# A change to a kernel

A Trainium2 kernel in raw Bass. Each change is traced through the code before it is run; then its result is given, and at the end why.

## The inputs

From the reference program:

~~~python
kernel_name = 'mk_decoder_postln_d1_seqx_r8_25d5a0'
~~~

The reference program's inputs, by name, type and shape:

~~~text
x: float32 [32, 128, 128]
ctx_1024: float32 [32, 128, 128]
L0_attn_Wq: float32 [128, 128]
L0_attn_bq: float32 [128]
L0_attn_Wk: float32 [128, 128]
L0_attn_bk: float32 [128]
L0_attn_Wv: float32 [128, 128]
L0_attn_bv: float32 [128]
L0_xattn_Wq: float32 [128, 128]
L0_xattn_Wk: float32 [128, 128]
L0_xattn_Wv: float32 [128, 128]
L0_xattn_Wo: float32 [128, 128]
L0_ffn_gate_w: float32 [8, 128]
L0_ffn_gate_b: float32 [8]
L0_ffn_w1: float32 [8, 128, 256]
L0_ffn_b1: float32 [8, 256]
L0_ffn_w2: float32 [8, 256, 128]
L0_ffn_b2: float32 [8, 128]
~~~

## The kernel

This version passes the check below. Parts that the changes do not touch are left out, as marked.

~~~python
import concourse.bass as bass
from concourse import mybir
from contextlib import ExitStack
F32 = mybir.dt.float32
BF16 = mybir.dt.bfloat16
F32R = mybir.dt.float32r
ALU = mybir.AluOpType
ACT = mybir.ActivationFunctionType
AX = mybir.AxisListType.X
P = 128
EPS = 1e-5
MASKED = -1e30
LOWEST = -3e38
def decoder_layer(nc, x, x_t, ctx_t, w_qkv, b_qkv, xwq_t, xwk_t, xwv_t, xwo_t, gate_t, gate_b, w1, b1, w2, b2, out):
    NB, S, D = x.shape
    E, _, HID = w1.shape
    GB = 2
    T = GB * S
    NG = NB // GB
    NH, DH = 16, 8
    NJ = NH // 2
    QUADS = NH // 4
    UNITS = GB * QUADS
    LAG = 2
    SCALE = float(DH) ** -0.5
    NHB = HID // P
    K_OUT = 32
    Q_PART = [0, 0, 0, 1, 1, 2]
    K_PART = [0, 1, 2, 0, 1, 0]
    TERMS = len(Q_PART)
    PAIR = 2 * DH
    M_ROW = TERMS * PAIR
    NMR = NJ * GB
    N_FILLS = 9
    assert D == P and S == P and NHB == 2 and M_ROW + 6 <= P
    with ExitStack() as ctx:
        def sb(name, shape, dt=F32):
            return ctx.enter_context(nc.sbuf_tensor(name, shape, dt))
        def sem(name):
            return ctx.enter_context(nc.semaphore(name))
# ... lines 41 to 60 left out
        gate_s = sb("gate_s", [P, P])
# ... lines 62 to 91 left out
        nm_p = sb("nm_p", [P, 2, 3, NMR], BF16)
        mT = sb("mT", [2 * 3 * NMR, S], BF16)
# ... lines 94 to 100 left out
        x2T = sb("x2T", [P, T])
        x2_hi = sb("x2_hi", [P, T], F32R)
        x2_lo = sb("x2_lo", [P, T], F32R)
        lg = sb("lg", [P, GB, 2 * E])
# ... lines 105 to 122 left out
        W = [ctx.enter_context(nc.psum_tensor(f"W{n}", [P, 512], F32)) for n in range(5)]
        HB = [ctx.enter_context(nc.psum_tensor(f"HB{n}", [P, 512], F32)) for n in range(2)]
        YB = ctx.enter_context(nc.psum_tensor("YB", [P, 512], F32))
# ... lines 126 to 136 left out
        p1_done, p2_done, exp_done, oT_done, onT_done, mT_done = (sem(n) for n in ("p1_done", "p2_done", "exp_done", "oT_done", "onT_done", "mT_done"))
        x2T_done, x2_hi_done, eg_done, gT_done, h_done = (sem(n) for n in ("x2T_done", "x2_hi_done", "eg_done", "gT_done", "h_done"))
        nmax_done, rs1_done, kn_done, kv_done, gh_done, r1_done, x1_done = (
            sem(n) for n in ("nmax_done", "rs1_done", "kn_done", "kv_done", "gh_done", "r1_done", "x1_done"))
        vaug_done, rest_done, p3_done, q_zb_done, nm_done, nm_step = (
            sem(n) for n in ("vaug_done", "rest_done", "p3_done", "q_zb_done", "nm_done", "nm_step"))
        rden_done, on_done, r2_done, x2_done, x2_lo_done = (sem(n) for n in ("rden_done", "on_done", "r2_done", "x2_done", "x2_lo_done"))
        lg_done, top_step, sum_step, gates_done, acc0_done = (sem(n) for n in ("lg_done", "top_step", "sum_step", "gates_done", "acc0_done"))
        acc_done, o_done = sem("acc_done"), sem("o_done")
# ... lines 146 to 149 left out
        rstd_done = [sem(f"rstd{n}_done") for n in range(3)]
        def wait(eng, s, value):
            if not (isinstance(value, int) and value <= 0):
                eng.wait_ge(s, value)
        def hold(eng, s, value):
            at_least = value if isinstance(value, int) else eng.snap(eng.to_reg(value))
            eng.wait_ge(consts_ready, 1)
            eng.wait_ge(s, at_least)
        def waits(eng, *pairs):
            known = [(s, v if isinstance(v, int) else eng.snap(eng.to_reg(v))) for s, v in pairs]
            for s, v in known:
                wait(eng, s, v)
        def turn(t, par, do):
            def run(step, back, *more):
                if not isinstance(t, int) or 0 <= t - back < NG:
                    do(step, t - back, (par + back) % 2, *more)
            run("project", 0)
            run("score_maxima", 1, 0)
            run("score_maxima", 1, 1)
            run("transpose_x2", 2)
            run("score_maxima", 1, 2)
            run("load_next", -1)
            run("score_maxima", 1, 3)
            run("gate_logits", 2)
            run("hidden", 2, 0)
            run("score_maxima", 1, 4)
            run("top_two", 2)
            run("hidden", 2, 1)
            run("score_maxima", 1, 5)
            run("weigh", 2)
            run("score_maxima", 1, 6)
            run("gates", 2)
            run("score_maxima", 1, 7)
            run("normalise_k", 0)
            run("split_maxima", 1)
            run("transpose_gates", 2)
            run("landmarks", 0)
            run("gate_bias", 2)
            run("send_maxima", 1)
            run("expert_out", 2, 0)
            run("key_products", 0)
            run("project_k", 0)
            run("hidden", 2, 2)
            run("combine_products", 0)
            run("expert_out", 2, 1)
            run("self_output", 0)
            run("load_next_x", -1)
            run("split_k", 0)
            run("hidden", 2, 3)
            run("attend", 1, 0)
            run("attend", 1, 1)
            run("expert_out", 2, 2)
            run("norm_x1", 0)
            run("attend", 1, 2)
            run("hidden", 2, 4)
            run("attend", 1, 3)
            run("expert_out", 2, 3)
            run("transpose_x1", 0)
            run("attend", 1, 4)
            run("hidden", 2, 5)
            run("project_q", 0)
            run("attend", 1, 5)
            run("expert_out", 2, 4)
            run("split_q", 0)
            run("attend", 1, 6)
            run("hidden", 2, 6)
            run("normalise", 1, 0)
            run("attend", 1, 7)
            run("expert_out", 2, 5)
            run("transpose_on", 1, 0)
            run("attend", 1, 8)
            run("norm_out", 3)
            run("cross_output", 1, 0)
            run("attend", 1, 9)
            run("spread_q", 0)
            run("hidden", 2, 7)
            run("normalise", 1, 1)
            run("expert_out", 2, 6)
            run("transpose_on", 1, 1)
            run("project_v", 0)
            run("cross_output", 1, 1)
            run("expert_out", 2, 7)
            run("norm_x2", 1)
        LOOP = (3, NG - 1)
        def pipeline(eng, do):
            for t in range(LOOP[0]):
                turn(t, t % 2, do)
            with eng.Fori(LOOP[0], LOOP[1] - 1, 2) as t:
                turn(t, LOOP[0] % 2, do)
                turn(t + 1, (LOOP[0] + 1) % 2, do)
            for t in range(LOOP[1], NG + 3):
                turn(t, t % 2, do)
        assert (LOOP[1] - LOOP[0]) % 2 == 0
        block = ctx.enter_context(nc.Block())
        @block.sync
        def _(sp):
            def load_tokens_t(g):
                wait(sp, qkv_ps, g * GB)
                sp.dma_start(xT_s[:, :], x_t[:, bass.ds(g * T, T)]).then_inc(xT_in, 16)
            def load_tokens(g):
                wait(sp, r1_done, g * GB)
                sp.dma_start(x_s[:, :, :], x[bass.ds(g * GB, GB), :, :].rearrange("b s d -> s b d")).then_inc(x_in, 16)
            def load_context(g):
                waits(sp, (v_ps, g), (kq_ps, 2 * g))
                sp.dma_start(cT_s[:, :], ctx_t[:, bass.ds(g * T, T)]).then_inc(cT_in, 16)
            def do(step, g, par, *more):
                if step == "send_maxima":
                    sp.wait_ge(mT_done, g + 1)
                    for n in range(2):
                        sp.dma_start(q_zb[M_ROW + 3 * n:M_ROW + 3 * n + 3, n, :, :, :].rearrange("p j b s -> p (j b s)"),
                                     mT[3 * NMR * n:3 * NMR * (n + 1), :]).then_inc(m_in, 16)
                elif step == "load_next" and not (isinstance(g, int) and g == 0):
                    load_tokens_t(g)
                elif step == "load_next_x" and not (isinstance(g, int) and g == 0):
                    load_tokens(g)
                elif step in ("split_k", "split_q"):
                    q = step == "split_q"
                    if q:
                        waits(sp, (q_zb_done, 2 * g), (p1_done, 2 * g + 2))
                    else:
                        waits(sp, (st_ps, UNITS * (g - 1)), (p1_done, 2 * g + 1))
                    for part, done in ((0, None), (1, p2_done), (2, p3_done)):
                        if done:
                            sp.wait_ge(done, 2 * g + 1 + q)
                        for n in range(TERMS):
                            rows = slice(PAIR * n, PAIR * n + PAIR)
                            if (Q_PART if q else K_PART)[n] == part:
                                dst = q_dn[rows, :, :, :] if q else k_dn[rows, par, :, :, :]
                                sp.dma_start(dst.rearrange("d j b s -> d j (b s)"), parts[:, q, part, :]).then_inc(q_in if q else k_in, 16)
                elif step == "project_v" and not (isinstance(g, int) and g == NG - 1):
                    load_context(g + 1)
# ... lines 281 to 288 left out
            sp.wait_ge(dve_set, 3)
            sp.dma_start(gate_s[:, 0:E], gate_t).then_inc(expert_w_in, 16)
            sp.dma_start(b2_s[0:E, :], b2).then_inc(expert_w_in, 16)
            sp.dma_start(b1_s[:, :, :], b1).then_inc(expert_w_in, 16)
# ... lines 293 to 297 left out
        def _(pool):
# ... lines 299 to 321 left out
            pool.affine_select(out=par_tmp[:, :], in_=par_tmp[:, :], compare_op=ALU.is_ge, fill=0.0,
                               base=DH - 1, pattern=[[PAIR, P // PAIR]], channel_multiplier=-1).then_inc(const_step, 1)
            def inverse_deviation(g, n):
                pool.wait_ge(mv_done[n], g + 1)
                pool.tensor_tensor(veps[n][:, :], mv[n][:, :, 1], eps_s[:, :], ALU.add).then_inc(veps_done[n], 1)
                pool.wait_ge(veps_done[n], g + 1)
                pool.tensor_tensor(rstd[n][:, :], veps[n][:, :], mhalf[:, :], ALU.pow).then_inc(rstd_done[n], 1)
            def do(step, g, par, *more):
                if step == "self_output":
                    inverse_deviation(g, 0)
                elif step == "attend":
                    for u in [more[0] - 1] if 1 <= more[0] <= UNITS else []:
                        hold(pool, exp_done, UNITS * g + u + 1)
                        pool.affine_select(out=at[:, u % 3, :, :], in_=at[:, u % 3, :, :], compare_op=ALU.is_ge, fill=0.0,
                                           base=0, pattern=[[0, 4], [1, S]], channel_multiplier=-1).then_inc(sel_done, 1)
                elif step == "norm_x2":
                    inverse_deviation(g, 1)
                elif step == "norm_out":
                    inverse_deviation(g, 2)
                    hold(pool, o_done, GB * (g + 1))
                    pool.dma_start(out[bass.ds(g * GB, GB), :, :].rearrange("b s d -> s b d"), o_s[:, :, :]).then_inc(gateb_in_stores, 16)
            pipeline(pool, do)
            pool.wait_ge(gateb_in_stores, 16 * (NG + 1))
        @block.scalar
        def _(act):
            def do(step, g, par, *more):
# ... lines 348 to 352 left out
                elif step == "project":
                    for b in range(GB):
                        act.wait_ge(nmax_done, GB * g + b + 1)
                        if b == 0:
                            wait(act, eqT_ps, g)
                            wait(act, kv_done, GB * g)
                            wait(act, x1_done, GB * g)
                        for n in range(2):
                            act.activation(eqk[:, b, n, :], W[4 - b][:, n * D:n * D + D], ACT.Exp, bias=nmax1[:, b, n:n + 1],
                                           accum_out=sum1[:, b, n:n + 1]).then_inc(e_done, 1)
                elif step == "transpose_gates":
                    act.wait_ge(gT_ps, g + 1)
                    act.activation(gT[:, :, :], W[2][:, 0:T].rearrange("p (b s) -> p b s", b=GB), ACT.Copy).then_inc(gT_done, 1)
                elif step == "weigh":
                    act.wait_ge(top_step, 7 * g + 6)
                    act.activation(eg[:, :, :], lsh[:, :, :], ACT.Exp).then_inc(eg_done, 1)
                elif step == "landmarks":
                    act.wait_ge(eqT_ps, g + 1)
                    act.activation(eqT[:, :], W[0][:, 0:T], ACT.Copy).then_inc(eqT_done, 1)
                    act.wait_ge(mk_ps, g + 1)
                    act.activation(mkkv[:, :, 0, :], W[1][:, 0:T].rearrange("p (b d) -> p b d", b=GB), ACT.Copy).then_inc(mk_done, 1)
                elif step == "send_maxima":
                    act.wait_ge(mT_ps, g + 1)
                    act.activation(mT[:, :], W[2][0:2 * 3 * NMR, 0:S // 2].bitcast(BF16), ACT.Copy).then_inc(mT_done, 1)
                elif step == "key_products":
                    act.wait_ge(gh_ps, g + 1)
                    act.activation(gh[:, :, :, :], W[0][:, :].rearrange("p (b n d) -> p b n d", b=GB, n=2), ACT.Copy).then_inc(gh_done, 1)
                elif step == "combine_products":
                    act.wait_ge(r_ps, g + 1)
                    act.activation(r_s[:, :, :], W[1][:, 0:T].rearrange("p (b d) -> p b d", b=GB), ACT.Copy).then_inc(r_done, 1)
                elif step == "transpose_x1":
                    act.wait_ge(x1T_ps, g + 1)
                    act.activation(x1T[:, :], W[4][:, 0:T], ACT.Copy).then_inc(x1T_done, 1)
                elif step in ("split_k", "split_q"):
                    q = step == "split_q"
                    act.wait_ge(kq_ps, 2 * g + 1 + q)
                    wait(act, q_in if q else k_in, 16 * TERMS * g)
                    act.activation(parts[:, q, 0, :], W[4][:, T * q:T * q + T], ACT.Copy).then_inc(p1_done, 1)
                    act.wait_ge(rest_done, 2 * g + 1 + q)
                    act.activation(parts[:, q, 1, :], rest[:, q, :], ACT.Copy).then_inc(p2_done, 1)
                elif step == "attend":
                    for u in more if more[0] < UNITS else []:
                        act.wait_ge(st_ps, UNITS * g + u + 1)
                        wait(act, av_ps, UNITS * g + u - 2)
                        act.activation(at[:, u % 3, :, :], W[u % 2][:, :].rearrange("p (h s) -> p h s", h=4),
                                       ACT.Exp, scale=SCALE).then_inc(exp_done, 1)
                elif step == "normalise":
                    for b in more:
                        act.wait_ge(av_ps, UNITS * g + QUADS * (b + 1))
                        act.activation(oT[:, b, :, :], W[2 + b][:, :].rearrange("p (c s) -> p c s", c=QUADS), ACT.Copy).then_inc(oT_done, 1)
                elif step == "transpose_on":
                    for b in more:
                        act.wait_ge(onT_ps, GB * g + b + 1)
                        act.activation(onT[:, b, :], W[2 + b][:, 0:S], ACT.Copy).then_inc(onT_done, 1)
                elif step == "project_v":
                    act.wait_ge(v_ps, g + 1)
                    act.activation(vaug[:, :, :, 0:DH], W[0][:, 0:T].rearrange("p (b h d) -> p b h d", b=GB, h=NH), ACT.Copy).then_inc(vaug_done, 1)
                elif step == "transpose_x2":
                    act.wait_ge(x2T_ps, g + 1)
                    act.activation(x2_hi[:, :], W[2][:, 0:T], ACT.Copy).then_inc(x2_hi_done, 1)
                    act.activation(x2T[:, :], W[2][:, 0:T], ACT.Copy).then_inc(x2T_done, 1)
            act.wait_ge(consts_ready, 1)
            act.wait_ge(expert_w_in, 16 * 5)
            act.activation(w1_hi[:, :, :], w1_s[:, :, :], ACT.Copy).then_inc(w1_hi_done, 1)
            pipeline(act, do)
        @block.tensor
        def _(pe):
            mm = nc.tensor.matmul
            def do(step, g, par, *more):
                first = isinstance(g, int) and g == 0
                if step == "gate_logits":
                    pe.wait_ge(x2T_done, g + 1)
                    pe.wait_ge(x2_lo_done, g + 1)
                    for b in range(GB):
                        last = mm(W[2][:, b * P:b * P + P], x2T[:, b * S:b * S + S], gate_s[:, :], start=True, stop=True)
                    last.then_inc(lg_ps, 1)
                elif step == "hidden":
                    e = more[0]
                    if e == 0:
                        pe.wait_ge(x2_hi_done, g + 1)
                    if e >= 2:
                        pe.wait_ge(h_done, NHB * (E * g + e - 1))
                    for n in range(NHB):
                        block_n = slice(n * P, n * P + P)
                        for w, v in ((w1_lo, x2_hi), (w1_hi, x2_lo), (w1_hi, x2_hi)):
                            last = mm(HB[e % 2][:, n * T:n * T + T], w[:, e, block_n], v[:, :], start=(w is w1_lo), stop=(w is w1_hi and v is x2_hi))
                    last.then_inc(h_ps, 1)
                elif step == "expert_out":
                    e = more[0]
                    pe.wait_ge(h_done, NHB * (E * g + e + 1))
                    wait(pe, acc_done, GB * (E * g + e))
                    for b in range(GB):
                        for n in range(NHB):
                            last = mm(YB[:, b * D:b * D + D], hs[:, e % 2, n, b * S:b * S + S], w2_s[:, e, n, :],
                                      start=(n == 0), stop=(n == NHB - 1))
                    last.then_inc(ye_ps, 1)
                elif step == "project":
                    pe.wait_ge(xT_in, 16 * (g + 1))
                    if first:
                        pe.wait_ge(attn_w_in, 16)
                        pe.wait_ge(bias_ready, 1)
                        pe.wait_ge(consts_ready, 1)
                    wait(pe, rest_done, 2 * g)
                    wait(pe, r2_done, GB * (g - 1))
                    for b in range(GB):
                        mm(W[4 - b][:, 0:3 * D], xT_s[:, b * S:b * S + S], wqkv_s[:, :], start=True, stop=False)
                        mm(W[4 - b][:, 0:3 * D], ones_b[:, :], bias_m[:, :], start=False, stop=True).then_inc(qkv_ps, 1)
                elif step == "score_maxima":
                    if more[0] == 0:
                        pe.wait_ge(k_in, 16 * TERMS * (g + 1))
                        pe.wait_ge(q_zb_done, 2 * (g + 1))
                        pe.wait_ge(vaug_done, g + 1)
                        wait(pe, exp_done, UNITS * g)
                    for u in more:
                        b, quad = u // QUADS, u % QUADS
# ... lines 468 to 485 left out
                elif step == "landmarks":
                    pe.wait_ge(e_done, 2 * GB * (g + 1))
                    wait(pe, nm_done, UNITS * g)
                    for b in range(GB):
                        last = nc.tensor.transpose(W[0][:, b * S:b * S + S], eqk[:, b, 0, :], ident[:, :])
                    last.then_inc(eqT_ps, 1)
                    pe.wait_ge(kn_done, GB * (g + 1))
                    mm(W[1][:, 0:T], pairs[:, :], kn[:, :, :], start=True, stop=True).then_inc(mk_ps, 1)
                elif step == "send_maxima":
                    pe.wait_ge(nm_step, 4 * (g + 1))
                    wait(pe, acc0_done, g)
                    nc.tensor.transpose(W[2][0:2 * 3 * NMR, 0:S // 2].bitcast(BF16), nm_p[:, :, :, :].rearrange("p n k r -> p (n k r)"),
                                        ident_b[:, :]).then_inc(mT_ps, 1)
                elif step == "key_products":
                    pe.wait_ge(mk_done, g + 1)
                    pe.wait_ge(eqT_done, g + 1)
                    pe.wait_ge(kv_done, GB * (g + 1))
                    for b in range(GB):
                        last = mm(W[0][:, b * 2 * D:(b + 1) * 2 * D], kn[:, b, :], mkkv[:, b, :, :], start=True, stop=True)
                    last.then_inc(gh_ps, 1)
                elif step == "combine_products":
# ... lines 507 to 510 left out
                elif step == "self_output":
                    pe.wait_ge(r_done, g + 1)
                    wait(pe, mT_done, g)
                    for b in range(GB):
                        last = mm(W[2][:, b * D:b * D + D], eqT[:, b * S:b * S + S], r_s[:, b, :], start=True, stop=True)
                    last.then_inc(attn_ps, 1)
                elif step == "project_k":
                    pe.wait_ge(cT_in, 16 * (g + 1))
                    pe.wait_ge(kv_done, GB * (g + 1))
                    if first:
                        pe.wait_ge(xattn_w_in, 64)
                    mm(W[4][:, 0:T], xwk_s[:, :], cT_s[:, :], start=True, stop=True).then_inc(kq_ps, 1)
                elif step == "transpose_x1":
                    pe.wait_ge(rest_done, 2 * g + 1)
# ... lines 525 to 528 left out
                elif step == "project_q":
                    pe.wait_ge(x1T_done, g + 1)
                    mm(W[4][:, T:2 * T], xwq_s[:, :], x1T[:, :], start=True, stop=True).then_inc(kq_ps, 1)
                elif step == "attend":
                    if more[0] == 0:
# ... lines 534 to 557 left out
                elif step == "project_v":
                    wait(pe, exp_done, UNITS * g)
                    for b in range(GB):
                        last = mm(W[0][:, b * D:b * D + D], cT_s[:, b * S:b * S + S], xwv_s[:, :], start=True, stop=True)
# ... lines 562 to 568 left out
                elif step == "transpose_on":
                    for b in more:
                        pe.wait_ge(on_done, GB * g + b + 1)
                        nc.tensor.transpose(W[2 + b][:, 0:S], on[:, b, :], ident[:, :]).then_inc(onT_ps, 1)
                elif step == "cross_output":
                    for b in more:
                        pe.wait_ge(onT_done, GB * g + b + 1)
                        mm(W[2 + b][:, D:2 * D], onT[:, b, :], xwo_s[:, :], start=True, stop=True).then_inc(y_ps, 1)
                elif step == "transpose_x2":
                    pe.wait_ge(x2_done, GB * (g + 1))
# ... lines 579 to 586 left out
        def _(dve):
# ... lines 588 to 600 left out
            dve.wait_ge(bias_step, 1)
            dve.tensor_tensor(bias_r[:, :], bias_bc[:, :], bias_p[:, 0, :], ALU.subtract).then_inc(bias_step, 1)
            dve.wait_ge(bias_step, 2)
            dve.tensor_copy(bias_p[:, 1, :], bias_r[:, :]).then_inc(bias_step, 1)
            dve.wait_ge(bias_step, 3)
            dve.tensor_tensor(bias_p[:, 2, :], bias_r[:, :], bias_p[:, 1, :], ALU.subtract).then_inc(bias_step, 1)
            dve.tensor_scalar(bias_t[:, 0, :], bias_p[:, 0, :], ident[:, 0:1], None, ALU.mult).then_inc(bias_step, 1)
            dve.wait_ge(bias_step, 5)
# ... lines 609 to 611 left out
            def moments(g, n, src):
                for b in range(GB):
                    last = dve.bn_stats(stats[n][:, b, :], src[:, b, :])
                last.then_inc(stats_done[n], 1)
                hold(dve, stats_done[n], g + 1)
                for b in range(GB):
                    last = dve.bn_aggr(mv[n][:, b, :], stats[n][:, b, :])
                last.then_inc(mv_done[n], 1)
            def norm(g, n, src, dst, done):
                dve.wait_ge(rstd_done[n], g + 1)
                for b in range(GB):
                    dve.tensor_scalar(dst[:, b, :], src[:, b, :], mv[n][:, b, 0:1], rstd[n][:, b:b + 1], ALU.subtract, ALU.mult).then_inc(done, 1)
            def do(step, g, par, *more):
                if step == "gate_logits":
                    dve.wait_ge(lg_ps, g + 1)
                    dve.tensor_tensor(lg[:, :, 0:E], W[2][:, 0:T].rearrange("p (b e) -> p b e", b=GB)[:, :, 0:E],
                                      gateb_s[:, :].unsqueeze(1).broadcast_to([P, GB, E]), ALU.add).then_inc(lg_done, 1)
                    hold(dve, lg_done, g + 1)
                    for b in range(GB):
                        dve.max(top[:, b, :], lg[:, b, 0:E]).then_inc(top_step, 1)
                    dve.wait_ge(top_step, 7 * g + 2)
                    dve.tensor_copy(two[:, :, 0:2], top[:, :, 0:2]).then_inc(top_step, 1)
                    dve.tensor_tensor(lsh[:, :, :], lg[:, :, 0:E], top[:, :, 0:1].broadcast_to([P, GB, E]), ALU.subtract).then_inc(top_step, 1)
                elif step == "top_two":
                    hold(dve, top_step, 7 * g + 4)
                    for b in range(GB):
                        dve.match_replace(rep[:, b, :], two[:, b, :], lg[:, b, :], LOWEST).then_inc(top_step, 1)
                    dve.wait_ge(top_step, 7 * g + 6)
                    dve.tensor_tensor(chosen[:, :, :], lg[:, :, 0:E], rep[:, :, 0:E], ALU.not_equal).then_inc(top_step, 1)
                elif step == "weigh":
                    dve.wait_ge(eg_done, g + 1)
# ... lines 643 to 647 left out
                elif step == "gates":
                    dve.wait_ge(sum_step, 3 * g + 3)
                    dve.tensor_tensor(gates[:, :, 0:E], gmul[:, :, :], grec[:, :].unsqueeze(2).broadcast_to([P, GB, E]), ALU.mult).then_inc(gates_done, 1)
                elif step == "gate_bias":
                    dve.wait_ge(b2_ps, g + 1)
                    dve.tensor_tensor(acc[:, par, :, :], W[2][:, T:2 * T].rearrange("p (b d) -> p b d", b=GB), x2[:, :, :], ALU.add).then_inc(acc0_done, 1)
                elif step == "expert_out":
                    e = more[0]
                    dve.wait_ge(ye_ps, E * g + e + 1)
                    for b in range(GB):
                        if e:
                            dve.wait_ge(acc_done, GB * (E * g + e - 1) + b + 1)
                        else:
                            dve.wait_ge(acc0_done, g + 1)
                        dve.scalar_tensor_tensor(acc[:, par, b, :], YB[:, b * D:b * D + D], gates[:, b, e:e + 1], acc[:, par, b, :],
                                                 ALU.mult, ALU.add).then_inc(acc_done, 1)
                elif step == "norm_x1":
                    norm(g, 0, r1, x1[:, par, :, :], x1_done)
                elif step == "norm_x2":
                    dve.wait_ge(r2_done, GB * (g + 1))
                    moments(g, 1, r2)
                    norm(g, 1, r2, x2, x2_done)
                    if isinstance(g, int) and g == 0:
                        dve.wait_ge(w1_hi_done, 1)
                        dve.tensor_tensor(w1_lo[:, :, :], w1_s[:, :, :], w1_hi[:, :, :].bitcast(F32), ALU.subtract).then_inc(w1_lo_done, 1)
                elif step == "norm_out":
                    dve.wait_ge(acc_done, GB * E * (g + 1))
                    moments(g, 2, acc[:, par, :, :])
                    dve.wait_ge(gateb_in_stores, 16 * (g + 1))
                    norm(g, 2, acc[:, par, :, :], o_s, o_done)
                elif step == "project":
                    for b in range(GB):
                        dve.wait_ge(qkv_ps, GB * g + b + 1)
                        wait(dve, e_done, 2 * GB * g)
                        dve.tensor_reduce(nmax1[:, b, :], W[4 - b][:, 0:2 * D].rearrange("p (n d) -> p n d", n=2), AX, ALU.max,
                                          negate=True).then_inc(nmax_done, 1)
                elif step == "spread_q":
                    dve.wait_ge(q_in, 16 * TERMS * (g + 1))
                    wait(dve, st_ps, UNITS * g)
                    for n in range(2):
                        dve.tensor_scalar(q_zb[:, n, :, :, :], q_dn[:, :, :, :], parity[:, n:n + 1], None, ALU.mult).then_inc(q_zb_done, 1)
                elif step == "score_maxima":
                    for u in more:
                        b, quad = u // QUADS, u % QUADS
                        dve.wait_ge(s_ps, UNITS * g + u + 1)
                        dve.tensor_reduce(nm[:, :, 2 * quad:2 * quad + 2, b], W[u % 2][:, :].rearrange("p (j r s) -> p r j s", j=2, r=2), AX,
                                          ALU.max, negate=True).then_inc(nm_done, 1)
                elif step == "split_maxima":
                    dve.wait_ge(nm_done, UNITS * (g + 1))
                    wait(dve, mT_ps, g)
                    src = nm[:, :, :, :].rearrange("p n j b -> p n (j b)")
                    res = nm_r[:, :, :, :].rearrange("p n j b -> p n (j b)")
                    dve.tensor_copy(nm_p[:, :, 0, :], src).then_inc(nm_step, 1)
                    dve.wait_ge(nm_step, 4 * g + 1)
                    dve.tensor_tensor(res, src, nm_p[:, :, 0, :], ALU.subtract).then_inc(nm_step, 1)
                    dve.wait_ge(nm_step, 4 * g + 2)
                    dve.tensor_copy(nm_p[:, :, 1, :], res).then_inc(nm_step, 1)
                    dve.wait_ge(nm_step, 4 * g + 3)
                    dve.tensor_tensor(nm_p[:, :, 2, :], res, nm_p[:, :, 1, :], ALU.subtract).then_inc(nm_step, 1)
                elif step == "normalise_k":
                    for b in range(GB):
# ... lines 709 to 712 left out
                    for b in range(GB):
                        dve.scalar_tensor_tensor(mkkv[:, b, 1, :], eqk[:, b, 1, :], rs1[:, b, 1:2], W[4 - b][:, 2 * D:3 * D],
                                                 ALU.mult, ALU.mult).then_inc(kv_done, 1)
                elif step == "self_output":
                    dve.wait_ge(x_in, 16 * (g + 1))
                    dve.wait_ge(attn_ps, g + 1)
                    for b in range(GB):
                        dve.scalar_tensor_tensor(r1[:, b, :], W[2][:, b * D:b * D + D], rs1[:, b, 0:1], x_s[:, b, :],
                                                 ALU.mult, ALU.add).then_inc(r1_done, 1)
                    dve.wait_ge(r1_done, GB * (g + 1))
                    moments(g, 0, r1)
                elif step in ("split_k", "split_q"):
                    q = step == "split_q"
                    dve.wait_ge(p1_done, 2 * g + 1 + q)
                    dve.tensor_tensor(rest[:, q, :], W[4][:, T * q:T * q + T], parts[:, q, 0, :], ALU.subtract).then_inc(rest_done, 1)
                    dve.wait_ge(p2_done, 2 * g + 1 + q)
                    dve.tensor_tensor(parts[:, q, 2, :], rest[:, q, :], parts[:, q, 1, :], ALU.subtract).then_inc(p3_done, 1)
                elif step == "normalise":
                    for b in more:
                        dve.wait_ge(oo_ps, GB * g + b + 1)
                        heads = W[2 + b][:, :].rearrange("p (h k) -> p h k", k=K_OUT)
                        dve.reciprocal(rden[:, b, :], heads[:, :, DH]).then_inc(rden_done, 1)
                        dve.wait_ge(rden_done, GB * g + b + 1)
                        dve.tensor_tensor(on[:, b, :].rearrange("p (h d) -> p h d", h=NH), heads[:, :, 0:DH],
                                          rden[:, b, :].unsqueeze(2).broadcast_to([P, NH, DH]), ALU.mult).then_inc(on_done, 1)
                elif step == "cross_output":
                    for b in more:
                        dve.wait_ge(y_ps, GB * g + b + 1)
                        dve.tensor_tensor(r2[:, b, :], W[2 + b][:, D:2 * D], x1[:, par, b, :], ALU.add).then_inc(r2_done, 1)
                elif step == "transpose_x2":
                    dve.wait_ge(x2T_done, g + 1)
                    dve.tensor_tensor(x2_lo[:, :], W[2][:, 0:T], x2_hi[:, :].bitcast(F32), ALU.subtract).then_inc(x2_lo_done, 1)
            dve.wait_ge(gateb_in_stores, 16)
            pipeline(dve, do)
_ORDER = ["x", "x_t", "ctx_t", "w_qkv", "b_qkv", "xwq_t", "xwk_t", "xwv_t", "xwo_t", "gate_t", "gate_b", "w1", "b1", "w2", "b2"]
def kernel(**inputs):
    import numpy as _np
    import concourse.bacc as _bacc
# ... lines 751 to 755 left out
    def by_parity(w):
        return w.T.reshape(d, 8, 2, 8).transpose(0, 2, 3, 1).reshape(d, d)
# ... lines 758 to 776 left out
    for name in _ORDER:
        v = _np.ascontiguousarray(laid[name])
        arrays[f"in_{name}"] = v
        args.append(nc.dram_tensor(f"in_{name}", v.shape, _mybir.dt.from_np(v.dtype), kind="ExternalInput").ap())
    args.append(nc.dram_tensor("out_0", a["x"].shape, _mybir.dt.float32, kind="ExternalOutput").ap())
# ... lines 782 to 785 left out
~~~

## The check

Each version is built for the chip and then run in the instruction-level simulator with its race detector on. The run must end, and the outputs must be finite and agree with the reference within bounds. A version can fail by a data race, a semaphore race, a deadlock, NaN or inf, wrong values, a read of memory that it has not written, or a refusal by the build. The simulator fills memory that was never written with NaN and refuses most reads of bytes that still belong to an earlier tile.

## Change 1, to the kernel above

~~~diff
--- before.py
+++ after.py
@@ -164,72 +164,86 @@
                 if not isinstance(t, int) or 0 <= t - back < NG:
                     do(step, t - back, (par + back) % 2, *more)
             run("project", 0)
+            run("moments_x2", 2)
             run("score_maxima", 1, 0)
             run("score_maxima", 1, 1)
+            run("norm_x2", 2)
             run("transpose_x2", 2)
             run("score_maxima", 1, 2)
             run("load_next", -1)
             run("score_maxima", 1, 3)
             run("gate_logits", 2)
+            run("score_maxima", 1, 4)
             run("hidden", 2, 0)
-            run("score_maxima", 1, 4)
             run("top_two", 2)
+            run("score_maxima", 1, 5)
             run("hidden", 2, 1)
-            run("score_maxima", 1, 5)
             run("weigh", 2)
             run("score_maxima", 1, 6)
             run("gates", 2)
+            run("expert_out", 2, 0)
             run("score_maxima", 1, 7)
             run("normalise_k", 0)
             run("split_maxima", 1)
             run("transpose_gates", 2)
             run("landmarks", 0)
+            run("send_maxima", 1)
             run("gate_bias", 2)
-            run("send_maxima", 1)
-            run("expert_out", 2, 0)
+            run("gather", 2, 0)
+            run("hidden", 2, 2)
             run("key_products", 0)
             run("project_k", 0)
-            run("hidden", 2, 2)
+            run("expert_out", 2, 1)
+            run("first_part", 0, 0)
+            run("gather", 2, 1)
             run("combine_products", 0)
-            run("expert_out", 2, 1)
+            run("other_parts", 0, 0)
+            run("hidden", 2, 3)
             run("self_output", 0)
             run("load_next_x", -1)
-            run("split_k", 0)
-            run("hidden", 2, 3)
             run("attend", 1, 0)
+            run("expert_out", 2, 2)
             run("attend", 1, 1)
-            run("expert_out", 2, 2)
+            run("gather", 2, 2)
             run("norm_x1", 0)
+            run("hidden", 2, 4)
             run("attend", 1, 2)
-            run("hidden", 2, 4)
+            run("expert_out", 2, 3)
+            run("gather", 2, 3)
             run("attend", 1, 3)
-            run("expert_out", 2, 3)
             run("transpose_x1", 0)
+            run("hidden", 2, 5)
             run("attend", 1, 4)
-            run("hidden", 2, 5)
             run("project_q", 0)
+            run("expert_out", 2, 4)
+            run("first_part", 0, 1)
+            run("gather", 2, 4)
             run("attend", 1, 5)
-            run("expert_out", 2, 4)
-            run("split_q", 0)
+            run("collect", 1, 0)
+            run("other_parts", 0, 1)
+            run("hidden", 2, 6)
             run("attend", 1, 6)
-            run("hidden", 2, 6)
             run("normalise", 1, 0)
+            run("expert_out", 2, 5)
+            run("gather", 2, 5)
             run("attend", 1, 7)
-            run("expert_out", 2, 5)
             run("transpose_on", 1, 0)
+            run("moments_out", 3)
             run("attend", 1, 8)
+            run("cross_output", 1, 0)
             run("norm_out", 3)
-            run("cross_output", 1, 0)
             run("attend", 1, 9)
+            run("collect", 1, 1)
             run("spread_q", 0)
             run("hidden", 2, 7)
             run("normalise", 1, 1)
             run("expert_out", 2, 6)
+            run("gather", 2, 6)
             run("transpose_on", 1, 1)
             run("project_v", 0)
             run("cross_output", 1, 1)
             run("expert_out", 2, 7)
-            run("norm_x2", 1)
+            run("gather", 2, 7)
         LOOP = (3, NG - 1)
         def pipeline(eng, do):
             for t in range(LOOP[0]):
@@ -262,8 +276,8 @@
                     load_tokens_t(g)
                 elif step == "load_next_x" and not (isinstance(g, int) and g == 0):
                     load_tokens(g)
-                elif step in ("split_k", "split_q"):
-                    q = step == "split_q"
+                elif step == "first_part":
+                    q = more[0]
                     if q:
                         waits(sp, (q_zb_done, 2 * g), (p1_done, 2 * g + 2))
                     else:
@@ -334,10 +348,11 @@
                         hold(pool, exp_done, UNITS * g + u + 1)
                         pool.affine_select(out=at[:, u % 3, :, :], in_=at[:, u % 3, :, :], compare_op=ALU.is_ge, fill=0.0,
                                            base=0, pattern=[[0, 4], [1, S]], channel_multiplier=-1).then_inc(sel_done, 1)
-                elif step == "norm_x2":
+                elif step == "moments_x2":
                     inverse_deviation(g, 1)
+                elif step == "moments_out":
+                    inverse_deviation(g, 2)
                 elif step == "norm_out":
-                    inverse_deviation(g, 2)
                     hold(pool, o_done, GB * (g + 1))
                     pool.dma_start(out[bass.ds(g * GB, GB), :, :].rearrange("b s d -> s b d"), o_s[:, :, :]).then_inc(gateb_in_stores, 16)
             pipeline(pool, do)
@@ -373,7 +388,7 @@
                     act.activation(mkkv[:, :, 0, :], W[1][:, 0:T].rearrange("p (b d) -> p b d", b=GB), ACT.Copy).then_inc(mk_done, 1)
                 elif step == "send_maxima":
                     act.wait_ge(mT_ps, g + 1)
-                    act.activation(mT[:, :], W[2][0:2 * 3 * NMR, 0:S // 2].bitcast(BF16), ACT.Copy).then_inc(mT_done, 1)
+                    act.activation(mT[:, :], W[3][0:2 * 3 * NMR, 0:S // 2].bitcast(BF16), ACT.Copy).then_inc(mT_done, 1)
                 elif step == "key_products":
                     act.wait_ge(gh_ps, g + 1)
                     act.activation(gh[:, :, :, :], W[0][:, :].rearrange("p (b n d) -> p b n d", b=GB, n=2), ACT.Copy).then_inc(gh_done, 1)
@@ -383,11 +398,13 @@
                 elif step == "transpose_x1":
                     act.wait_ge(x1T_ps, g + 1)
                     act.activation(x1T[:, :], W[4][:, 0:T], ACT.Copy).then_inc(x1T_done, 1)
-                elif step in ("split_k", "split_q"):
-                    q = step == "split_q"
+                elif step == "first_part":
+                    q = more[0]
                     act.wait_ge(kq_ps, 2 * g + 1 + q)
                     wait(act, q_in if q else k_in, 16 * TERMS * g)
                     act.activation(parts[:, q, 0, :], W[4][:, T * q:T * q + T], ACT.Copy).then_inc(p1_done, 1)
+                elif step == "other_parts":
+                    q = more[0]
                     act.wait_ge(rest_done, 2 * g + 1 + q)
                     act.activation(parts[:, q, 1, :], rest[:, q, :], ACT.Copy).then_inc(p2_done, 1)
                 elif step == "attend":
@@ -396,7 +413,7 @@
                         wait(act, av_ps, UNITS * g + u - 2)
                         act.activation(at[:, u % 3, :, :], W[u % 2][:, :].rearrange("p (h s) -> p h s", h=4),
                                        ACT.Exp, scale=SCALE).then_inc(exp_done, 1)
-                elif step == "normalise":
+                elif step == "collect":
                     for b in more:
                         act.wait_ge(av_ps, UNITS * g + QUADS * (b + 1))
                         act.activation(oT[:, b, :, :], W[2 + b][:, :].rearrange("p (c s) -> p c s", c=QUADS), ACT.Copy).then_inc(oT_done, 1)
@@ -409,8 +426,8 @@
                     act.activation(vaug[:, :, :, 0:DH], W[0][:, 0:T].rearrange("p (b h d) -> p b h d", b=GB, h=NH), ACT.Copy).then_inc(vaug_done, 1)
                 elif step == "transpose_x2":
                     act.wait_ge(x2T_ps, g + 1)
+                    act.activation(x2T[:, :], W[2][:, 0:T], ACT.Copy).then_inc(x2T_done, 1)
                     act.activation(x2_hi[:, :], W[2][:, 0:T], ACT.Copy).then_inc(x2_hi_done, 1)
-                    act.activation(x2T[:, :], W[2][:, 0:T], ACT.Copy).then_inc(x2T_done, 1)
             act.wait_ge(consts_ready, 1)
             act.wait_ge(expert_w_in, 16 * 5)
             act.activation(w1_hi[:, :, :], w1_s[:, :, :], ACT.Copy).then_inc(w1_hi_done, 1)
@@ -422,14 +439,15 @@
                 first = isinstance(g, int) and g == 0
                 if step == "gate_logits":
                     pe.wait_ge(x2T_done, g + 1)
-                    pe.wait_ge(x2_lo_done, g + 1)
-                    for b in range(GB):
-                        last = mm(W[2][:, b * P:b * P + P], x2T[:, b * S:b * S + S], gate_s[:, :], start=True, stop=True)
+                    wait(pe, acc_done, GB * E * g)
+                    for b in range(GB):
+                        last = mm(YB[:, b * P:b * P + P], x2T[:, b * S:b * S + S], gate_s[:, :], start=True, stop=True)
                     last.then_inc(lg_ps, 1)
                 elif step == "hidden":
                     e = more[0]
                     if e == 0:
                         pe.wait_ge(x2_hi_done, g + 1)
+                        pe.wait_ge(x2_lo_done, g + 1)
                     if e >= 2:
                         pe.wait_ge(h_done, NHB * (E * g + e - 1))
                     for n in range(NHB):
@@ -440,7 +458,10 @@
                 elif step == "expert_out":
                     e = more[0]
                     pe.wait_ge(h_done, NHB * (E * g + e + 1))
-                    wait(pe, acc_done, GB * (E * g + e))
+                    if e == 0:
+                        pe.wait_ge(lg_done, g + 1)
+                    else:
+                        pe.wait_ge(acc_done, GB * (E * g + e))
                     for b in range(GB):
                         for n in range(NHB):
                             last = mm(YB[:, b * D:b * D + D], hs[:, e % 2, n, b * S:b * S + S], w2_s[:, e, n, :],
@@ -493,8 +514,11 @@
                     mm(W[1][:, 0:T], pairs[:, :], kn[:, :, :], start=True, stop=True).then_inc(mk_ps, 1)
                 elif step == "send_maxima":
                     pe.wait_ge(nm_step, 4 * (g + 1))
-                    wait(pe, acc0_done, g)
-                    nc.tensor.transpose(W[2][0:2 * 3 * NMR, 0:S // 2].bitcast(BF16), nm_p[:, :, :, :].rearrange("p n k r -> p (n k r)"),
+                    if isinstance(g, int) and g + 1 >= NG:
+                        pe.wait_ge(r2_done, GB * g)
+                    else:
+                        pe.wait_ge(kv_done, GB * (g + 2))
+                    nc.tensor.transpose(W[3][0:2 * 3 * NMR, 0:S // 2].bitcast(BF16), nm_p[:, :, :, :].rearrange("p n k r -> p (n k r)"),
                                         ident_b[:, :]).then_inc(mT_ps, 1)
                 elif step == "key_products":
                     pe.wait_ge(mk_done, g + 1)
@@ -624,7 +648,7 @@
             def do(step, g, par, *more):
                 if step == "gate_logits":
                     dve.wait_ge(lg_ps, g + 1)
-                    dve.tensor_tensor(lg[:, :, 0:E], W[2][:, 0:T].rearrange("p (b e) -> p b e", b=GB)[:, :, 0:E],
+                    dve.tensor_tensor(lg[:, :, 0:E], YB[:, 0:T].rearrange("p (b e) -> p b e", b=GB)[:, :, 0:E],
                                       gateb_s[:, :].unsqueeze(1).broadcast_to([P, GB, E]), ALU.add).then_inc(lg_done, 1)
                     hold(dve, lg_done, g + 1)
                     for b in range(GB):
@@ -651,7 +675,7 @@
                 elif step == "gate_bias":
                     dve.wait_ge(b2_ps, g + 1)
                     dve.tensor_tensor(acc[:, par, :, :], W[2][:, T:2 * T].rearrange("p (b d) -> p b d", b=GB), x2[:, :, :], ALU.add).then_inc(acc0_done, 1)
-                elif step == "expert_out":
+                elif step == "gather":
                     e = more[0]
                     dve.wait_ge(ye_ps, E * g + e + 1)
                     for b in range(GB):
@@ -663,16 +687,18 @@
                                                  ALU.mult, ALU.add).then_inc(acc_done, 1)
                 elif step == "norm_x1":
                     norm(g, 0, r1, x1[:, par, :, :], x1_done)
-                elif step == "norm_x2":
+                elif step == "moments_x2":
                     dve.wait_ge(r2_done, GB * (g + 1))
                     moments(g, 1, r2)
+                elif step == "norm_x2":
                     norm(g, 1, r2, x2, x2_done)
                     if isinstance(g, int) and g == 0:
                         dve.wait_ge(w1_hi_done, 1)
                         dve.tensor_tensor(w1_lo[:, :, :], w1_s[:, :, :], w1_hi[:, :, :].bitcast(F32), ALU.subtract).then_inc(w1_lo_done, 1)
-                elif step == "norm_out":
+                elif step == "moments_out":
                     dve.wait_ge(acc_done, GB * E * (g + 1))
                     moments(g, 2, acc[:, par, :, :])
+                elif step == "norm_out":
                     dve.wait_ge(gateb_in_stores, 16 * (g + 1))
                     norm(g, 2, acc[:, par, :, :], o_s, o_done)
                 elif step == "project":
@@ -721,10 +747,12 @@
                                                  ALU.mult, ALU.add).then_inc(r1_done, 1)
                     dve.wait_ge(r1_done, GB * (g + 1))
                     moments(g, 0, r1)
-                elif step in ("split_k", "split_q"):
-                    q = step == "split_q"
+                elif step == "first_part":
+                    q = more[0]
                     dve.wait_ge(p1_done, 2 * g + 1 + q)
                     dve.tensor_tensor(rest[:, q, :], W[4][:, T * q:T * q + T], parts[:, q, 0, :], ALU.subtract).then_inc(rest_done, 1)
+                elif step == "other_parts":
+                    q = more[0]
                     dve.wait_ge(p2_done, 2 * g + 1 + q)
                     dve.tensor_tensor(parts[:, q, 2, :], rest[:, q, :], parts[:, q, 1, :], ALU.subtract).then_inc(p3_done, 1)
                 elif step == "normalise":
@@ -741,7 +769,8 @@
                         dve.tensor_tensor(r2[:, b, :], W[2 + b][:, D:2 * D], x1[:, par, b, :], ALU.add).then_inc(r2_done, 1)
                 elif step == "transpose_x2":
                     dve.wait_ge(x2T_done, g + 1)
-                    dve.tensor_tensor(x2_lo[:, :], W[2][:, 0:T], x2_hi[:, :].bitcast(F32), ALU.subtract).then_inc(x2_lo_done, 1)
+                    dve.wait_ge(x2_hi_done, g + 1)
+                    dve.tensor_tensor(x2_lo[:, :], x2T[:, :], x2_hi[:, :].bitcast(F32), ALU.subtract).then_inc(x2_lo_done, 1)
             dve.wait_ge(gateb_in_stores, 16)
             pipeline(dve, do)
 _ORDER = ["x", "x_t", "ctx_t", "w_qkv", "b_qkv", "xwq_t", "xwk_t", "xwv_t", "xwo_t", "gate_t", "gate_b", "w1", "b1", "w2", "b2"]
~~~

### Trace

1. Hunks in order.
   - Turn list: `moments_x2`/`norm_x2` now run with back 2 at the start of the next turn. `split_*` becomes `first_part`/`other_parts`. `gather` is split from `expert_out`, `collect` from `normalise`, `moments_out` from `norm_out`. `send_maxima` precedes `gate_bias`.
   - SP: `first_part` takes q from `more[0]`, and now precedes `load_next_x` on SP as before.
   - Pool: `inverse_deviation(g, 1)` and `(g, 2)` go under the moments steps.
   - ACT: mT is read from W[3], parts 0 and 1 are separate steps, oT is copied in `collect`, and x2T is copied before x2_hi.
   - PE: gate logits go to YB behind acc_done, and the x2_lo_done wait moves to hidden 0. `expert_out` waits lg_done for e = 0. The mT transpose goes to W[3] behind kv_done or r2_done, and the acc0_done wait is gone.
   - DVE: lg is read from YB, x2_lo reads x2T behind x2_hi_done, and the steps are split to match.

2. Constants: GB 2, T 256, UNITS 8, QUADS 4, E 8 (hidden and expert_out run 0 to 7), NMR 16. The mT target is 96 partitions in one bank.

3. W[3] before the transpose in turn t, g = t-1. `project` of group t fills W[4] and W[3]. Readers of W[3] are nmax, Exp and `kv`. The wait is `kv_done, GB * (g + 2)` = 2(t+1), meaning all kv of group t. At t = 1 the value is 4, which is group 1. kv for b=1 uses eqk from the Exp of W[3], and PE's earlier `landmarks` waited `e_done, 2 * GB * (g + 1)`. Both readers are finished. In loop turns g+1 < NG, so the else arm is right.

4. Last turn of that step, t = NG, g = NG-1: no `project` runs. W[3] was last read by r2 of group NG-2, whose count is 2(NG-1) = `GB * g`. At t = NG-1, g = NG-2, kv_done 2·NG is reachable. No impossible value arises.

5. Could kv_done wait on something after PE's transpose? On DVE `normalise_k` stands before `split_maxima`, and its printed inputs are the qkv product and Exp, both issued earlier. Lines 709-712 are left out; PE's `landmarks` already waits kn_done ahead of this. No cycle appears.

6. W[3] after the transpose: the next writer is attend's second batch for group t-1. For t < NG, `self_output` has `wait(pe, mT_done, g)` with g = t, hence all mT reads through group t-1, and it precedes attend. For t = NG it does not run. Attend 0 needs the m_in rows, which SP sends only after `sp.wait_ge(mT_done, g + 1)`. The PE wait is in left-out lines 534-557, but the first batch in W[2] had the same need. Nothing printed opens a race.

7. The removed `wait(pe, acc0_done, g)` kept PE off W[2] while DVE's `gate_bias` read columns 256:512. The next PE write of W[2] is now `self_output`. Is it ordered? `expert_out` e = 1 comes earlier on PE and waits `acc_done, GB * (E * g + 1)`; those increments come from gather 0, which waits `acc0_done, g + 1`. That closes the bank conflict in every turn that has a group t-2; without one there is no reader.

8. W[2] and x2: ACT now copies x2T first, so lg may start before x2_hi has been read out. The next PE write to W[2] is `transpose_gates`. Hidden 0, earlier on PE, waits x2_hi_done and x2_lo_done. DVE no longer touches W[2] there; it reads x2T after x2T_done, and x2_hi after x2_hi_done. x2T is an F32 copy of the same values, so the low part is unchanged. x2T's next overwrite follows the next PE transpose, which comes after PE waited on x2_lo_done.

9. YB: gate_logits of group g waits acc_done 16g, all gathers of g-1. For g = 0 it is skipped and nothing preceded. The reader is DVE's lg add. Then expert_out 0 waits `lg_done, g + 1`, and e ≥ 1 waits gather e-1. The read view of 256 columns split by b=2 matches writes at b*128. YB is properly handed over.

10. Norm of x2: r2 of group t-2 is written in turn t-1 and read at the start of turn t, before this turn's `cross_output` overwrites it on the same DVE queue. x2 is overwritten after the previous turn's gate_bias. PE's transpose waits x2_done in the same turn. Group 0's w1_lo is produced in `norm_x2` at t = 2, before hidden 0; PE's wait for it is in omitted lines. At t = NG+1 group NG-1 still gets its norm.

11. Deadlock walk, early half. PE: project, maxima 0,1, transpose_x2. DVE: project, moments, maxima 0,1, norm; Pool's moments step heads its turn. Then expert_out 0 needs lg_done and ACT hidden 0, both earlier. gather 0 follows gate_bias on DVE; expert_out 1 follows project_k on PE. DVE first_part needs project_k, and gather 1 needs expert_out 1, which needs gather 0. ACT combine_products needs PE's product after expert_out 1. SP's first_part waits for p2 and p3, and these do not need `load_next_x` of this turn: x_in for group t came from the turn before.

12. Second half. expert_out 2 to 4 need gathers 1 to 3, each earlier on DVE. `collect` 0 waits av_ps 8g+4; with LAG 2, attend 5 issues unit 3, and ACT reaches collect after attend 5. collect 1 waits 8g+8, from attend 9. PE's later `normalise` work writes the banks once oT is done (its lines are left out). Hidden 5 on ACT sits after attend 3, and PE's expert_out 3 precedes attend 3. Pool's moments_out follows its attend 7, which needs the exponential of unit 6 only; DVE norm_out waits for it, and PE depends on nothing behind that. These chains run back to earlier entries.

13. Part buffers: ACT first_part waits k_in/q_in 16·6·g before touching parts, so other_parts inherits it. DVE rewrites rest only after waiting the prior p2_done. W[4] is protected by `rest_done, 2 * g + 1` before transpose_x1 and `rest_done, 2 * g` before project.

14. acc: moments_out handles group t-3 while gathers use t-2's other parity; the same parity is rewritten a turn later, after norm_out. o_s still waits gateb_in_stores 16(g+1). Nothing collides.

15. Forecast: no fault emerges. The riskiest new access is PE's mT transpose into W[3], closed by `pe.wait_ge(kv_done, GB * (g + 2))` and the r2_done arm. The removed acc0_done wait is covered through acc_done at expert_out 1. The remaining doubt lies in omitted attend lines.

Verdict before the run: it passes the check (chance of passing: 86 in 100).

### Result

The version passed the check.

## Why change 1 passed

A near version failed with a data race:

~~~text
RaceCondition: Single-core race (core 0)
READ(x2_lo) without proper synchronization with prior op WRITE(x2_lo) which is DVE instruction #1292, but this READ is only synchronized with DVE instructions through #1291.
Prior Instruction I-4448 : DVE TensorTensor wait:S[x2_hi_done]>=16 out=[dt.float32r@x2_lo_set:[[256, 128], [1, 256]]] in=[dt.float32@x2T_set:[[256, 128], [1, 256]], dt.float32@x2_hi_set:[[256, 128], [1, 256]]] op=AluOpType.subtract  update:S[x2_lo_done]++1
[cut]
~~~

From that version to this one:

~~~diff
--- before.py
+++ after.py
@@ -448,4 +448,5 @@
                     if e == 0:
                         pe.wait_ge(x2_hi_done, g + 1)
+                        pe.wait_ge(x2_lo_done, g + 1)
                     if e >= 2:
                         pe.wait_ge(h_done, NHB * (E * g + e - 1))
~~~

The change lets the gate logits start early. It takes `pe.wait_ge(x2_lo_done, g + 1)` out of PE's `gate_logits`, where it had also covered the later `hidden` matmuls. The logits read only `x2T`, but `hidden` multiplies `w1_hi` by `x2_lo`. `pe.wait_ge(x2_hi_done, g + 1)` proves that ACT wrote `x2_hi`, not that DVE wrote `x2_lo`. DVE waits on that same semaphore before it starts `dve.tensor_tensor(x2_lo[:, :], x2T[:, :], ...)`, so for g = 15, in whose turn no `score_maxima` runs, PE and DVE are released together. This version places the `x2_lo_done` wait under `e == 0` in `hidden`, and in PE's program order it covers the later experts too.

The near version differs only by that line. Its message names the unordered write: DVE instruction #1292, the TensorTensor subtract that updates `x2_lo_done`, with the read covered only through #1291. Its wait `x2_hi_done>=16` is `g + 1` with g = 15. The message does not name the reader; it is likely a `hidden` matmul with `e == 0`. The rule comes from the message and the code: a read on another engine needs a wait that covers the producing write. The Trainium skill's overview of the architecture says likewise that engines synchronize only through semaphores.

On a chip. No chip run of this version is shown, and a pass in the simulator leaves that open.

The trace in hindsight. The forecast was right. Step 8 holds the deciding line, "Hidden 0, earlier on PE, waits x2_hi_done and x2_lo_done", but uses it for bank W[2], not for the read of `x2_lo`.
Step 1 is false in "now precedes `load_next_x` on SP as before": earlier `load_next_x` came before `split_k`.
Step 12 is false in "PE depends on nothing behind that": `expert_out` 7 waits for gather 6, and `transpose_on` 1 for `normalise` 1, both behind DVE's `norm_out`. No cycle follows, since Pool needs the exponentials of units up to 6 and DVE's moments, which stand ahead of `norm_out`.
Steps 5, 6, 10 and 12 lean on left-out lines; the pass settles those doubts for the simulator.

To carry over. When a wait moves from one step to a later one on the same engine, list every later read that it covered, and check that each still follows a wait that covers its own producer's write, not just one on the semaphore that merely releases that producer.
